# A change to a kernel

A Trainium2 kernel in raw Bass. Each change is traced through the code before it is run; then its result is given, and at the end why.

## The inputs

From the reference program:

~~~python
kernel_name = 'mk_prb_d1_jaxref_r2_97a8f7'
~~~

The reference program's inputs, by name, type and shape:

~~~text
L0_attn_x: float32 [1, 8192, 512]
L0_attn_W_zf: float32 [512, 256]
L0_attn_b_zf: float32 [256]
L0_attn_W_hf: float32 [512, 256]
L0_attn_b_hf: float32 [256]
L0_attn_W_zs: float32 [512, 256]
L0_attn_b_zs: float32 [256]
L0_attn_W_hs: float32 [512, 256]
L0_attn_b_hs: float32 [256]
L0_attn_W_g: float32 [512, 512]
L0_attn_b_g: float32 [512]
L0_ffn_Ws1: float32 [512, 256]
L0_ffn_Ws2: float32 [256, 512]
L0_ffn_W1: float32 [8, 512, 256]
L0_ffn_W2: float32 [8, 256, 512]
L0_ffn_Wr: float32 [512, 8]
~~~

## The kernel

This version passes the check below. Parts that the changes do not touch are left out, as marked.

~~~python
from contextlib import ExitStack
import concourse.bass as bass
from concourse import mybir
F32 = mybir.dt.float32
F32R = mybir.dt.float32r
I32 = mybir.dt.int32
ALU = mybir.AluOpType
ACT = mybir.ActivationFunctionType
AX_X = mybir.AxisListType.X
P = 128
TOK = 512
SB = TOK // P
EPS = 1e-5
def minlstm_gated_moe_kernel(
    nc, x, w_zf, b_zf, w_hf, b_hf, w_zs, b_zs, w_hs, b_hs, w_g, b_g, w_s1, w_s2, w_e1, w_e2, w_r, out
):
    _, S, D = x.shape
    DF = w_zf.shape[1]
    F = w_s1.shape[1]
    NE = w_r.shape[1]
    NT = S // TOK
    NB = S // P
    K = D // P
    KF = F // P
    assert 2 * DF == D and K == 4 and SB == 4 and KF == 2 and NT % 2 == 0 and S % TOK == 0
    Q = 32
    NQ = P // Q
    G = TOK // Q
    assert D == NQ * P and K == NQ
    NPJ = 6
    PU = 4 * K + KF
    ROUTED_GAP = -16.635532
    SAFE_DIST = 16.5 * 16.5 / D
    NORM_SHARE = 1.0 / 64.0
    x_v = x.rearrange("a (b p) d -> p (a b) d", p=P)
# ... lines 36 to 39 left out
    with ctx:
        def sb(name, shape, dt=F32):
            return ctx.enter_context(nc.sbuf_tensor(name, shape, dt))
        def sem(name):
            return ctx.enter_context(nc.semaphore(name))
# ... lines 45 to 49 left out
        wz_in, w2_in = sb("wz_in", [P, K, D])[:, :, :], sb("w2_in", [P, KF, D])[:, :, :]
        wr_in = sb("wr_in", [P, K, NE])
        x_tok = sb("x_tok", [P, SB, D])
        x_q = sb("x_q", [P, G, P])
# ... lines 54 to 66 left out
        h_hi, h_lo = sb("h_hi", [P, K, TOK], F32R), sb("h_lo", [P, K, TOK], F32R)
        gate = sb("gate", [P, K, TOK])
        relu = sb("relu", [P, KF, TOK])
        hid = sb("hid", [P, KF, TOK])
        hidT_hi, hidT_lo = sb("hidT_hi", [P, KF, TOK], F32R), sb("hidT_lo", [P, KF, TOK], F32R)
        y = sb("y", [P, G, P])
        yT_half = sb("yT_half", [P, 2, G // 2, Q])
        wg_in = gate[:, :, :]
        wh_in = y[:, :, :].rearrange("p (k a) b -> p k (a b)", k=K)
        fb_hid = hid[:, :, :].rearrange("p a (s f) -> p (a s) f", f=F)
        fb_relu_out = relu[:, 0, 0:F]
        w1_in = fb_hid
        bias = sb("bias", [P, 3 * K])
# ... lines 80 to 91 left out
        pj = [ctx.enter_context(nc.psum_tensor(f"pj{i}", [P, TOK], F32)) for i in range(NPJ)]
        tp = [ctx.enter_context(nc.psum_tensor(f"tp{i}", [P, TOK], F32)) for i in range(KF)]
        x0_loaded = [sem(f"x0_loaded{s}") for s in range(SB)]
        x_loaded, xn_moved, xq_loaded = sem("x_loaded"), sem("xn_moved"), sem("xq_loaded")
        bias_loaded = sem("bias_loaded")
        W = ["z", "h", "w1", "g", "w2", "r"]
        w_loaded = {n: sem(f"w_loaded_{n}") for n in W}
# ... lines 99 to 107 left out
        hid_hi_ready, hid_lo_ready = sem("hid_hi_ready"), sem("hid_lo_ready")
        products_done = sem("products_done")
        z_a_ready, zh_ready, scan_done = sem("z_a_ready"), sem("zh_ready"), sem("scan_done")
        h_hi_ready, h_lo_ready = sem("h_hi_ready"), sem("h_lo_ready")
        relu_ready, hid_ready = sem("relu_ready"), sem("hid_ready")
        gate_ready, gated_ready = sem("gate_ready"), sem("gated_ready")
        sum_ready, y_turned, y_ready, y_stored = (
            sem(n) for n in ("sum_ready", "y_turned", "y_ready", "y_stored"))
        out_turned, plus_x_ready = sem("out_turned"), sem("plus_x_ready")
        bound_step, dist_summed, flag_ready = sem("bound_step"), sem("dist_summed"), sem("flag_ready")
        Z_H, FFN1 = 0, 2 * K
        GATE = [10, 11, 13, 15]
        OUT = [12, 14, 16, 17]
        FFN1_DONE = FFN1 + KF
        def pj_bank(u):
            return pj[u % NPJ]
        def reached(eng, semaphore, value):
            if not (isinstance(value, int) and value <= 0):
                eng.wait_ge(semaphore, value)
        def tiles(eng, one_tile):
            one_tile(0, 0)
            with eng.Fori(0, NT // 2 - 1) as i:
                one_tile(2 * i + 1, 1)
                one_tile(2 * i + 2, 0)
            one_tile(NT - 1, 1, last=True)
# ... lines 133 to 136 left out
        fb_hid_turned, fb_hidT_ready, fb_y_done, fb_y_added = (
            sem(n) for n in ("fb_hid_turned", "fb_hidT_ready", "fb_y_done", "fb_y_added"))
        fb_routed, fb_route = sem("fb_routed"), sem("fb_route")
        fb_w1, fb_w2 = wz_in[:, :, 0:F], w2_in[:, :, :]
        fb_xT, fb_hidT = h, zh
        fb_y = y[:, :, :].rearrange("p (s a) b -> p s (a b)", s=SB)
        def load_rows(eng, dst, w, semaphore):
            rows = w.rearrange("(q j r) f -> q r j f", q=NQ, j=K)
            for q in range(NQ):
                eng.dma_start(dst[q * Q:(q + 1) * Q, :, :], rows[q]).then_inc(semaphore, 16)
        def columns(w, k, m):
            return w[:, k, m * P:(m + 1) * P]
        def loaded(w_in, m):
            return w_in.rearrange("p k (q m c) -> p k m q c", m=K, q=NQ)[:, :, m, :, :]
        def chunk(w, m):
            return w[:, :, m * P:(m + 1) * P].rearrange("p k (q c) -> p k q c", q=NQ)
        W_IN = {"z": (wz_in, wz_hi, wz_lo), "h": (wh_in, wh_hi, wh_lo), "g": (wg_in, wg_hi, wg_lo),
                "w2": (w2_in, w2_hi, w2_lo)}
        def feats(m):
            return slice(m * Q, (m + 1) * Q)
        def out_order(last):
            return ((10, 11, 12, 13), tuple(range(14, 14 + 2 * K))) if last else (GATE, OUT)
        def last_bank(half, m):
            return (tp[0], tp[1], pj_bank(GATE[2]), pj_bank(GATE[3]))[m] if half else pj_bank(OUT[m])
        block = ctx.enter_context(nc.Block())
        @block.sync
        def _(sp):
            def load_quad(t):
                for q in range(NQ):
                    sp.dma_start(x_q[q * Q:(q + 1) * Q, :, :], x_quad[q, :, bass.ts(t, G), :]).then_inc(xq_loaded, 16)
            def move_xn(t):
                sp.wait_ge(xn_ready, SB * t + SB)
                sp.wait_ge(xT_ready, K * t)
                xn_by_group = xn_q[:, :, :].rearrange("p (s i) j -> p s i j", i=NQ)
                for q in range(NQ):
                    for i in range(NQ):
                        sp.dma_start(xn_by_group[q * Q:(q + 1) * Q, :, i, :],
                                     x_tok[i * Q:(i + 1) * Q, :, q * P:(q + 1) * P]).then_inc(xn_moved, 16)
            def load_tok(t):
                sp.wait_ge(xn_moved, 16 * NQ * NQ * (t - 1))
                sp.dma_start(x_tok[:, :, :], x_v[:, bass.ts(t, SB), :]).then_inc(x_loaded, 16)
            def store(t):
                sp.wait_ge(y_ready, K * t + K)
                for q in range(NQ):
                    sp.dma_start(out_quad[q, :, bass.ts(t, G), :],
                                 y[q * Q:(q + 1) * Q, :, :]).then_inc(y_stored, 16)
            for s in range(SB - 1):
                sp.dma_start(x_tok[:, s, :], x_v[:, s, :]).then_inc(x0_loaded[s], 16)
            load_rows(sp, wz_in[:, :, 0:DF], w_zf, w_loaded["z"])
            load_rows(sp, wz_in[:, :, DF:D], w_zs, w_loaded["z"])
            sp.dma_start(x_tok[:, SB - 1, :], x_v[:, SB - 1, :]).then_inc(x0_loaded[SB - 1], 16)
            load_rows(sp, wh_in[:, :, 0:DF], w_hf, w_loaded["h"])
            load_rows(sp, wh_in[:, :, DF:D], w_hs, w_loaded["h"])
            load_rows(sp, w1_in, w_s1, w_loaded["w1"])
            sp.wait_ge(xn_ready, SB)
            sp.dma_start(x_tok[:, :, :], x_v[:, SB:2 * SB, :]).then_inc(x_loaded, 16)
            load_rows(sp, wg_in, w_g, w_loaded["g"])
            sp.dma_start(w2_in, w_s2.rearrange("(k p) f -> p k f", p=P)).then_inc(w_loaded["w2"], 16)
            sp.dma_start(wr_in[:, :, :], w_r.rearrange("(k p) e -> p k e", p=P)).then_inc(w_loaded["r"], 16)
            load_quad(0)
            move_xn(1)
            load_tok(2)
            with sp.Fori(1, NT - 2) as t:
# ... lines 200 to 203 left out
            store(NT - 3)
            load_quad(NT - 2)
            move_xn(NT - 1)
            store(NT - 2)
            load_quad(NT - 1)
            for half in range(2):
                sp.wait_ge(y_ready, K * (NT - 1) + (half + 1) * K)
                for q in range(2):
                    g = slice(half * (G // 2), (half + 1) * (G // 2))
                    sp.dma_start(out_quad[q, :, (NT - 1) * G:NT * G, :][:, g, :],
                                 y[q * Q:(q + 1) * Q, g, :]).then_inc(y_stored, 16)
            sp.wait_ge(flag_ready, 1)
            routed = sp.value_load(flag[0:1, 0:1])
            sp.wait_ge(y_stored, 16 * NQ * (NT + 1))
            with sp.If(routed > 0):
                with sp.Fori(0, NT) as t:
                    sp.wait_ge(y_stored, t * 16 + 16 * NQ * (NT + 1))
                    sp.dma_start(x_tok[:, :, :], x_v[:, bass.ts(t, SB), :]).then_inc(fb_loaded, 16)
                    sp.dma_start(fb_y, out_v[:, bass.ts(t, SB), :]).then_inc(fb_loaded, 16)
                    with sp.Fori(0, NE) as e:
# ... lines 224 to 226 left out
                    sp.wait_ge(fb_y_added, (t + 1) * (NE * SB) + 1)
                    sp.dma_start(out_v[:, bass.ts(t, SB), :], fb_y).then_inc(y_stored, 16)
                sp.wait_ge(y_stored, 16 * NQ * (NT + 1) + 16 * NT)
        @block.gpsimd
        def _(pool):
            pool.memset(ident[:, :], 0.0).then_inc(ident_zeroed, 1)
            pool.memset(minus_half[:, :], -0.5).then_inc(const_ready, 1)
            pool.memset(ones[:, :], 1.0).then_inc(const_ready, 1)
            pool.wait_ge(ident_zeroed, 1)
            pool.affine_select(out=ident[:, :], in_=ident[:, :], compare_op=ALU.not_equal, fill=1.0,
                               base=0, pattern=[[-1, P]], channel_multiplier=1).then_inc(ident_ready, 1)
            pool.memset(bias_rows[:, :, :], 0.0).then_inc(bias_zeroed, 1)
            pool.wait_ge(bias_zeroed, 1)
            for part, b, row in ((0, b_zf, 0), (0, b_zs, 8), (0, b_hf, 16), (0, b_hs, 24), (1, b_g, 0)):
                n = b.shape[0] // Q
                pool.dma_start(bias_rows[row:row + n, part, :], b.rearrange("(n c) -> n c", c=Q)).then_inc(bias_loaded, 16)
            def inverse_std(t):
                pool.wait_ge(var_eps_ready, t + SB)
                pool.tensor_tensor(mean_rstd[:, :, 1], var_eps[:, :], minus_half[:, :], ALU.pow).then_inc(rstd_ready, 1)
            pool.wait_ge(const_ready, 2)
            for s in range(SB):
                pool.wait_ge(var_eps_ready, s + 1)
                pool.tensor_tensor(mean_rstd[:, s, 1:2], var_eps[:, s:s + 1], minus_half[:, s:s + 1],
                                   ALU.pow).then_inc(rstd_ready, 1)
            pool.wait_ge(bias_turned, 1)
            by_kind = bias_cols[:, 0:3 * K * NQ].rearrange("c (v q m) -> c v q m", v=3, q=NQ)
            for q in range(NQ):
                pool.tensor_copy(bias[q * Q:(q + 1) * Q, :].rearrange("c (v m) -> c v m", v=3),
                                 by_kind[:, :, q, :]).then_inc(bias_spread, 1)
            pool.wait_ge(bias_spread, NQ)
            pool.tensor_scalar(neg_bz[:, :], bias[:, 0:K], -1.0, None, ALU.mult).then_inc(neg_bz_ready, 1)
            inverse_std(1)
            with pool.Fori(2, NT) as t:
                inverse_std(t)
        @block.scalar
        def _(act):
            act.preload_act_table(ACT.Sigmoid)
            def split_hi(n, m, loads=NQ):
                full, hi, _ = W_IN[n]
                act.wait_ge(w_loaded[n], 16 * loads)
                act.activation(chunk(hi, m), loaded(full, m), ACT.Copy).then_inc(w_hi[n], 1)
            def xT_hi_part(t, k):
                act.wait_ge(xT_ready, K * t + k + 1)
                reached(act, products_done, PU * t - PU + FFN1_DONE)
                act.activation(xT_hi[:, k, :], xT[:, k, :], ACT.Copy).then_inc(xT_hi_ready, 1)
            def x0T_hi_part(s):
                act.wait_ge(xT_ready, s + 1)
                act.activation(xT_hi[:, :, s * P:(s + 1) * P], pj[s + 1][:, :].rearrange("p (k r) -> p k r", k=K),
                               ACT.Copy).then_inc(xT_hi_ready, 1)
            def hid_hi_part(t, f):
                act.wait_ge(hid_ready, KF * t + f + 1)
                act.activation(hidT_hi[:, f, :], hid[:, f, :], ACT.Copy).then_inc(hid_hi_ready, 1)
            x0T_hi_part(0)
            x0T_hi_part(1)
            split_hi("z", 0, loads=2 * NQ)
            split_hi("h", 0, loads=2 * NQ)
            x0T_hi_part(2)
            x0T_hi_part(3)
            split_hi("z", 1, loads=2 * NQ)
            split_hi("h", 1, loads=2 * NQ)
            def one_tile(t, parity, last=False):
                first = isinstance(t, int) and t == 0
                gate_order, _ = out_order(last)
                for c in range(K):
                    act.wait_ge(products_done, PU * t + 2 * c + 1)
                    reached(act, scan_done, K * t + c - 1)
                    if first and c == 0:
                        act.wait_ge(neg_bz_ready, 1)
                    u = pj_bank(Z_H + 2 * c)
                    act.activation(z[:, c % 2, :], u[:, :], ACT.Sigmoid, bias=bias[:, c:c + 1]).then_inc(z_a_ready, 1)
                    act.activation(a[:, c % 2, :], u[:, :], ACT.Sigmoid, bias=neg_bz[:, c:c + 1], scale=-1.0).then_inc(z_a_ready, 1)
                    if c:
                        hi_part(t, c - 1)
                    if first and c < 2:
                        split_hi("z", c + 2, loads=2 * NQ)
                        split_hi("h", c + 2, loads=2 * NQ)
                    if first and c == 2:
                        act.wait_ge(w_loaded["w1"], 16 * NQ)
                        for f in range(KF):
                            cols = slice(f * P, (f + 1) * P)
                            act.activation(w1_hi[:, :, cols], w1_in[:, :, cols], ACT.Copy).then_inc(w_hi["w1"], 1)
                    if first and c == 3:
                        for m in range(K):
                            split_hi("g", m)
                for f in range(KF):
                    act.wait_ge(products_done, PU * t + FFN1 + f + 1)
                    reached(act, hid_ready, KF * t - KF + f + 1)
                    act.activation(relu[:, f, :], pj_bank(FFN1 + f)[:, :], ACT.Relu).then_inc(relu_ready, 1)
                    if f == 0:
                        hi_part(t, K - 1)
                for f in range(KF):
                    hid_hi_part(t, f)
                if first:
                    for m in range(K):
                        split_hi("w2", m, loads=1)
                for m in range(K):
                    act.wait_ge(products_done, PU * t + gate_order[m] + 1)
                    if m == 0:
                        reached(act, y_turned, K * t)
                    if first and m == 0:
                        act.wait_ge(w_ready["g"], K)
                    act.activation(gate[:, m, :], pj_bank(GATE[m])[:, :], ACT.Sigmoid,
                                   bias=bias[:, 2 * K + m:2 * K + m + 1]).then_inc(gate_ready, 1)
                    if not last:
                        xT_hi_part(t + 1, m)
                if last:
                    for half in range(2):
                        act.wait_ge(y_ready, K * t + (half + 1) * K)
                        for q in range(2, NQ):
                            g = slice(half * (G // 2), (half + 1) * (G // 2))
                            act.dma_start(out_quad[q, :, (NT - 1) * G:NT * G, :][:, g, :],
                                          y[q * Q:(q + 1) * Q, g, :]).then_inc(y_stored, 16)
            def hi_part(t, c):
                act.wait_ge(scan_done, K * t + c + 1)
                act.activation(h_hi[:, c, :], h[:, c, :], ACT.Copy).then_inc(h_hi_ready, 1)
            tiles(act, one_tile)
        @block.vector
        def _(dve):
            def ln_stats(t):
                reached(dve, x_loaded, 16 * t)
                reached(dve, mean_var_ready, SB * t)
                for s in range(SB):
                    dve.bn_stats(stats[:, s, :], x_tok[:, s, :]).then_inc(stats_ready, 1)
            def ln_stats_done(t):
                dve.wait_ge(stats_ready, SB * t + SB)
                reached(dve, ln_kept, t)
                reached(dve, xn_ready, SB * t)
            def ln_mean_var(t):
                for s in range(SB):
                    dve.bn_aggr(mean_rstd[:, s, :], stats[:, s, :]).then_inc(mean_var_ready, 1)
                dve.wait_ge(mean_var_ready, SB * t + SB)
                dve.tensor_scalar(var_eps[:, :], mean_rstd[:, :, 1], EPS, None, ALU.add).then_inc(var_eps_ready, 1)
            def keep_mean_rstd(t):
                dve.tensor_copy(mean_rstd_all[:, bass.ts(t, SB), :], mean_rstd[:, :, :]).then_inc(ln_kept, 1)
            def ln_apply(t):
                dve.wait_ge(rstd_ready, t + SB)
                keep_mean_rstd(t)
                for s in range(SB):
                    dve.tensor_scalar(x_tok[:, s, :], x_tok[:, s, :], mean_rstd[:, s, 0:1], mean_rstd[:, s, 1:2],
                                      ALU.subtract, ALU.mult).then_inc(xn_ready, 1)
            def turn_x(t, j):
                dve.wait_ge(xn_moved, 16 * NQ * NQ * t)
                reached(dve, xT_lo_ready, K * t - K + j + 1)
                dve.transpose(xT[:, j, :].rearrange("p (g r) -> p g r", r=Q),
                              xn_q[:, :, feats(j)]).then_inc(xT_ready, 1)
            def xT_lo_part(t, k):
                dve.wait_ge(xT_hi_ready, K * t + k + 1)
                dve.tensor_tensor(xT_lo[:, k, :], xT[:, k, :], xT_hi[:, k, :].bitcast(F32),
                                  ALU.subtract).then_inc(xT_lo_ready, 1)
            def x0_stats(s):
                dve.wait_ge(x0_loaded[s], 16)
                dve.bn_stats(stats[:, s, :], x_tok[:, s, :]).then_inc(stats_ready, 1)
                dve.wait_ge(stats_ready, s + 1)
                dve.bn_aggr(mean_rstd[:, s, :], stats[:, s, :]).then_inc(mean_var_ready, 1)
                dve.wait_ge(mean_var_ready, s + 1)
                dve.tensor_scalar(var_eps[:, s:s + 1], mean_rstd[:, s, 1:2], EPS, None, ALU.add).then_inc(var_eps_ready, 1)
            def x0_apply(s):
                dve.wait_ge(rstd_ready, s + 1)
                dve.tensor_scalar(xn_0[:, s, :].rearrange("p (k q c) -> p q k c", k=K, q=NQ),
                                  x_tok[:, s, :].rearrange("p (q k c) -> p q k c", k=K, q=NQ),
                                  mean_rstd[:, s, 0:1], mean_rstd[:, s, 1:2],
                                  ALU.subtract, ALU.mult).then_inc(xn_ready, 1)
            def x0T_lo_part(s):
                dve.wait_ge(xT_hi_ready, s + 1)
                tok = slice(s * P, (s + 1) * P)
                dve.tensor_tensor(xT_lo[:, :, tok], pj[s + 1][:, :].rearrange("p (k r) -> p k r", k=K),
                                  xT_hi[:, :, tok].bitcast(F32), ALU.subtract).then_inc(xT_lo_ready, 1)
            def split_lo(n, m):
                full, hi, lo = W_IN[n]
                dve.wait_ge(w_hi[n], m + 1)
                dve.tensor_tensor(chunk(lo, m), loaded(full, m), chunk(hi, m).bitcast(F32),
                                  ALU.subtract).then_inc(w_ready[n], 1)
            def split_lo_w1(f):
                cols = slice(f * P, (f + 1) * P)
                dve.wait_ge(w_hi["w1"], f + 1)
                dve.tensor_tensor(w1_lo[:, :, cols], w1_in[:, :, cols], w1_hi[:, :, cols].bitcast(F32),
                                  ALU.subtract).then_inc(w_ready["w1"], 1)
            def hid_lo_part(t, f):
                dve.wait_ge(hid_hi_ready, KF * t + f + 1)
                dve.tensor_tensor(hidT_lo[:, f, :], hid[:, f, :], hidT_hi[:, f, :].bitcast(F32),
                                  ALU.subtract).then_inc(hid_lo_ready, 1)
            def routing_bound():
                wr_i = wr_in[:, :, :].rearrange("p k (i a) -> p k i a", a=1).to_broadcast([P, K, NE, NE])
                wr_j = wr_in[:, :, :].rearrange("p k (a j) -> p k a j", a=1).to_broadcast([P, K, NE, NE])
                dve.wait_ge(w_loaded["r"], 16)
                dve.tensor_tensor(pair[:, :, :, 0:NE], wr_i, wr_j, ALU.subtract).then_inc(bound_step, 1)
                dve.tensor_scalar(pair[:, :, :, NE], wr_in[:, :, :], NORM_SHARE, None, ALU.mult).then_inc(bound_step, 1)
                dve.wait_ge(bound_step, 2)
                dve.tensor_tensor(pair_sq[:, :, :, :], pair[:, :, :, :], pair[:, :, :, :], ALU.mult).then_inc(bound_step, 1)
                dve.wait_ge(bound_step, 3)
                dve.tensor_reduce(dist[:, :], pair_sq[:, :, :, :].rearrange("p k i j -> p (i j) k"),
                                  AX_X, ALU.add).then_inc(bound_step, 1)
            def routing_flag():
                dve.wait_ge(dist_summed, 1)
                dve.tensor_reduce(far[:, :], tp[0][0:1, 0:NE * (NE + 1)], AX_X, ALU.max).then_inc(bound_step, 1)
                dve.wait_ge(bound_step, 5)
                dve.tensor_scalar(safe[:, :], far[:, :], SAFE_DIST, None, ALU.is_lt).then_inc(bound_step, 1)
                dve.wait_ge(bound_step, 6)
                dve.tensor_scalar(flag[:, :], safe[:, :], -1.0, 1.0, ALU.mult, ALU.add).then_inc(flag_ready, 1)
            def lo_part(t, c):
                dve.wait_ge(h_hi_ready, K * t + c + 1)
                dve.tensor_tensor(h_lo[:, c, :], h[:, c, :], h_hi[:, c, :].bitcast(F32),
                                  ALU.subtract).then_inc(h_lo_ready, 1)
            def one_tile(t, parity, last=False):
                first = isinstance(t, int) and t == 0
                _, out_index = out_order(last)
                for c in range(K):
                    if first and c < 3:
                        split_lo("z", c + 1)
                    if first and c == 3:
                        split_lo_w1(0)
                    dve.wait_ge(z_a_ready, 2 * (K * t + c) + 1)
                    dve.wait_ge(products_done, PU * t + 2 * c + 2)
                    reached(dve, scan_done, K * t + c - 1)
                    dve.scalar_tensor_tensor(zh[:, c % 2, :], pj_bank(Z_H + 2 * c + 1)[:, :], bias[:, K + c:K + c + 1],
                                             z[:, c % 2, :], ALU.add, ALU.mult).then_inc(zh_ready, 1)
                    if c:
                        lo_part(t, c - 1)
                    elif not last:
                        ln_stats(t + 1)
                    else:
                        routing_bound()
                    dve.wait_ge(z_a_ready, 2 * (K * t + c) + 2)
                    dve.wait_ge(zh_ready, K * t + c + 1)
                    reached(dve, gated_ready, K * t)
                    if c == 0 and not last:
                        ln_stats_done(t + 1)
                    dve.tensor_tensor_scan(h[:, c, :], a[:, c % 2, :], zh[:, c % 2, :],
                                           0.0 if first else h[:, c, TOK - 1:TOK],
                                           ALU.mult, ALU.add).then_inc(scan_done, 1)
                    if not last:
                        if c == 0:
                            ln_mean_var(t + 1)
                        if c == 1:
                            ln_apply(t + 1)
                    if first and c < 3:
                        split_lo("h", c + 1)
                    if first and c == 3:
                        split_lo_w1(1)
                        split_lo("g", 0)
                        split_lo("g", 1)
                if first:
                    dve.wait_ge(w_ready["w1"], KF)
                for f in range(KF):
                    dve.wait_ge(relu_ready, KF * t + f + 1)
                    dve.tensor_tensor(hid[:, f, :], pj_bank(FFN1 + f)[:, :], relu[:, f, :], ALU.mult).then_inc(hid_ready, 1)
                    if f == 0:
                        lo_part(t, K - 1)
# ... lines 475 to 477 left out
                if last:
                    routing_flag()
                def gated(m):
                    dve.wait_ge(gate_ready, K * t + m + 1)
                    dve.tensor_tensor(gate[:, m, :], gate[:, m, :], h[:, m, :], ALU.mult).then_inc(gated_ready, 1)
                def plus_ffn(m):
                    dve.wait_ge(products_done, PU * t + out_index[m] + 1)
                    dve.wait_ge(gated_ready, K * t + m + 1)
                    dve.tensor_tensor(gate[:, m, :], pj_bank(OUT[m])[:, :], gate[:, m, :], ALU.add).then_inc(sum_ready, 1)
                def turn_y(m):
                    if m == 0:
                        reached(dve, y_stored, 16 * NQ * t)
                    dve.wait_ge(sum_ready, K * t + m + 1)
                    dve.transpose(y[:, :, feats(m)], gate[:, m, :].rearrange("p (g r) -> p g r", r=Q)).then_inc(y_turned, 1)
                def plus_x(m):
                    if m == 0:
                        dve.wait_ge(xq_loaded, 16 * NQ * (t + 1))
                    dve.wait_ge(y_turned, K * t + m + 1)
                    dve.tensor_tensor(y[:, :, feats(m)], y[:, :, feats(m)], x_q[:, :, feats(m)], ALU.add).then_inc(y_ready, 1)
                def next_x(turns, split):
                    if not last:
                        for j in turns:
                            turn_x(t + 1, j)
                        for k in split:
                            xT_lo_part(t + 1, k)
                def turn_half(m, half):
                    g = slice(half * (G // 2), (half + 1) * (G // 2))
                    tok = slice(half * (TOK // 2), (half + 1) * (TOK // 2))
                    dve.wait_ge(products_done, PU * t + out_index[half * K + m] + 1)
                    dve.transpose(yT_half[:, m % 2, :, :],
                                  last_bank(half, m)[:, tok].rearrange("p (g r) -> p g r", r=Q)).then_inc(out_turned, 1)
                    dve.wait_ge(out_turned, half * K + m + 1)
                    dve.tensor_tensor(y[:, g, feats(m)], y[:, g, feats(m)], yT_half[:, m % 2, :, :], ALU.add).then_inc(y_ready, 1)
                if last:
                    for f in range(KF):
                        hid_lo_part(t, f)
                    for m in range(K):
                        gated(m)
                        dve.wait_ge(gated_ready, K * t + m + 1)
                        if m == 0:
                            dve.wait_ge(y_stored, 16 * NQ * t)
                        dve.transpose(y[:, :, feats(m)], gate[:, m, :].rearrange("p (g r) -> p g r", r=Q)).then_inc(y_turned, 1)
                        if m == 0:
                            dve.wait_ge(xq_loaded, 16 * NQ * (t + 1))
                        dve.wait_ge(y_turned, K * t + m + 1)
                        dve.tensor_tensor(y[:, :, feats(m)], y[:, :, feats(m)], x_q[:, :, feats(m)], ALU.add).then_inc(plus_x_ready, 1)
                    dve.wait_ge(plus_x_ready, K)
                    for half in range(2):
                        for m in range(K):
                            turn_half(m, half)
                    return
                next_x((0,), ())
                for f in range(KF):
                    hid_lo_part(t, f)
                if first:
                    for m in range(K):
# ... lines 534 to 555 left out
            x0_stats(0)
            x0_stats(1)
            x0_apply(0)
            x0_stats(2)
            x0_apply(1)
            x0T_lo_part(0)
            x0T_lo_part(1)
            split_lo("z", 0)
            x0_stats(3)
            x0_apply(2)
            split_lo("h", 0)
            x0_apply(3)
            dve.wait_ge(bias_loaded, 16 * 5)
            dve.transpose(bias_cols[:, :], bias_rows[:, :, :].rearrange("r a c -> r (a c)")).then_inc(bias_turned, 1)
            x0T_lo_part(2)
            x0T_lo_part(3)
            keep_mean_rstd(0)
            tiles(dve, one_tile)
            dve.wait_ge(flag_ready, 1)
            routed = dve.value_load(flag[0:1, 0:1])
            with dve.If(routed > 0):
                prob_flat = fb_prob[:, :, :].rearrange("p s e -> p (s e)")
                mean_rstd_flat = mean_rstd_all[:, :, :].rearrange("p b v -> p (b v)")
                dve.sem_inc(fb_y_added, 1)
                with dve.Fori(0, NT) as t:
# ... lines 581 to 588 left out
                    dve.wait_ge(fb_routed, t + 1)
                    dve.tensor_copy(fb_logits[:, :, :], tp[0][:, 0:SB * NE].rearrange("p (s e) -> p s e", e=NE)).then_inc(fb_route, 1)
                    for s in range(SB):
                        dve.max(fb_top8[:, s, :], tp[0][:, s * NE:(s + 1) * NE]).then_inc(fb_route, 1)
                    dve.wait_ge(fb_route, t * (SB + 5) + SB + 1)
                    dve.tensor_tensor(fb_gap[:, :], fb_top8[:, :, 1], fb_top8[:, :, 0], ALU.subtract).then_inc(fb_route, 1)
# ... lines 595 to 619 left out
        def _(pe):
            def three(dst, pairs, hook=None):
                for i, (s_hi, s_lo, m_hi, m_lo) in enumerate(pairs):
                    if hook:
                        hook(i)
                    for j, (st, mv) in enumerate(((s_hi, m_hi), (s_lo, m_hi), (s_hi, m_lo))):
                        end = i == len(pairs) - 1 and j == 2
                        mm = pe.matmul(dst, st, mv, start=(i == 0 and j == 0), stop=end)
                return mm
            def keep_busy(n):
                for _ in range(n):
                    pe.transpose(tp[0][:, 0:P], ident[:, :], ident[:, :])
            def one_tile(t, parity, last=False):
# ... lines 633 to 663 left out
                for f in range(KF):
                    if f == 0:
                        pe.wait_ge(z_a_ready, 2 * (K * t + 1) + 2)
                    else:
                        pe.wait_ge(zh_ready, K * t + 2)
                    if first:
                        pe.wait_ge(w_ready["w1"], f + 1)
                    three(pj_bank(FFN1 + f)[:, :],
                          [(columns(w1_hi, k, f), columns(w1_lo, k, f), xT_hi[:, k, :], xT_lo[:, k, :]) for k in range(K)],
                          ).then_inc(products_done, 1)
                if last:
                    pe.wait_ge(bound_step, 4)
                    pe.wait_ge(const_ready, 2)
                    pe.matmul(tp[0][0:1, 0:NE * (NE + 1)], ones[:, :], dist[:, :], start=True, stop=True).then_inc(dist_summed, 1)
                def gate_product(m):
                    if first:
                        pe.wait_ge(w_ready["g"], m + 1)
                    three(pj_bank(GATE[m])[:, :],
                          [(columns(wg_hi, k, m), columns(wg_lo, k, m), h_hi[:, k, :], h_lo[:, k, :]) for k in range(K)],
                          (lambda k: pe.wait_ge(h_lo_ready, K * t + k + 1)) if m == 0 else None,
                          ).then_inc(products_done, 1)
                def out_product(m, bank=None, tok=slice(0, TOK)):
                    bank = bank or pj_bank(OUT[m])
                    if first:
                        pe.wait_ge(w_ready["w2"], m + 1)
                    three(bank[:, tok],
                          [(columns(w2_hi, f, m), columns(w2_lo, f, m), hidT_hi[:, f, tok], hidT_lo[:, f, tok]) for f in range(KF)],
                          ).then_inc(products_done, 1)
                if last:
                    pe.wait_ge(z_a_ready, 2 * (K * t + 2) + 2)
                    gate_product(0)
                    pe.wait_ge(zh_ready, K * t + 3)
                    gate_product(1)
                    pe.wait_ge(zh_ready, K * t + 4)
                    gate_product(2)
                    pe.wait_ge(hid_ready, KF * t + 2)
                    gate_product(3)
                    pe.wait_ge(z_a_ready, 2 * (K * t + 3) + 2)
                    pe.wait_ge(hid_lo_ready, KF * t + KF)
                    for half in range(2):
                        tok = slice(half * (TOK // 2), (half + 1) * (TOK // 2))
                        for m in range(K):
                            if m >= 2:
                                pe.wait_ge(gate_ready, K * t + 2 * half + m - 1)
                            elif half:
                                pe.wait_ge(bound_step, 5)
                            out_product(m, last_bank(half, m), tok)
                    return
                pe.wait_ge(z_a_ready, 2 * (K * t + 2) + 2)
                gate_product(0)
                pe.wait_ge(zh_ready, K * t + 3)
                gate_product(1)
                pe.wait_ge(z_a_ready, 2 * (K * t + 3) + 2)
                pe.wait_ge(hid_lo_ready, KF * t + KF)
                out_product(0)
                pe.wait_ge(zh_ready, K * t + 4)
                gate_product(2)
                pe.wait_ge(hid_ready, KF * t + 1)
                out_product(1)
                pe.wait_ge(hid_ready, KF * t + 2)
                gate_product(3)
                pe.wait_ge(gate_ready, K * t + 1)
                out_product(2)
                pe.wait_ge(gate_ready, K * t + 2)
                out_product(3)
            pe.wait_ge(ident_ready, 1)
            keep_busy(28)
            for s in range(SB):
                pe.wait_ge(xn_ready, s + 1)
                for k in range(K):
                    mm = pe.transpose(pj[s + 1][:, k * P:(k + 1) * P], xn_0[:, s, k * P:(k + 1) * P], ident[:, :])
                mm.then_inc(xT_ready, 1)
                keep_busy(6)
            tiles(pe, one_tile)
            pe.wait_ge(flag_ready, 1)
            routed = pe.value_load(flag[0:1, 0:1])
            with pe.If(routed > 0):
                pe.wait_ge(y_ready, K * (NT + 1))
                pe.sem_inc(fb_y_done, 1)
                with pe.Fori(0, NT) as t:
                    pe.wait_ge(fb_xn_ready, (t + 1) * SB)
                    for k in range(K):
                        for s in range(SB):
                            mm = pe.transpose(pj[k][:, s * P:(s + 1) * P], xn_0[:, s, k * P:(k + 1) * P], ident[:, :])
# ... lines 748 to 773 left out
_INS = ['L0_attn_x', 'L0_attn_W_zf', 'L0_attn_b_zf', 'L0_attn_W_hf', 'L0_attn_b_hf', 'L0_attn_W_zs', 'L0_attn_b_zs',
        'L0_attn_W_hs', 'L0_attn_b_hs', 'L0_attn_W_g', 'L0_attn_b_g', 'L0_ffn_Ws1', 'L0_ffn_Ws2', 'L0_ffn_W1',
        'L0_ffn_W2', 'L0_ffn_Wr']
_OUTS = [((1, 8192, 512), 'float32')]
def kernel(**inputs):
# ... lines 779 to 784 left out
    for name in _INS:
        a = _np.ascontiguousarray(inputs[name])
        arrays[f"in_{name}_dram"] = a
        args.append(nc.dram_tensor(f"in_{name}_dram", a.shape, _mybir.dt.from_np(a.dtype), kind="ExternalInput").ap())
    for i, (shape, dtype) in enumerate(_OUTS):
        dt = _mybir.dt.from_np(_np.dtype(dtype))
        args.append(nc.dram_tensor(f"out_{i}_dram", shape, dt, kind="ExternalOutput").ap())
# ... lines 792 to 796 left out
~~~

## The check

Each version is built for the chip and then run in the instruction-level simulator with its race detector on. The run must end, and the outputs must be finite and agree with the reference within bounds. A version can fail by a data race, a semaphore race, a deadlock, NaN or inf, wrong values, a read of memory that it has not written, or a refusal by the build. The simulator fills memory that was never written with NaN and refuses most reads of bytes that still belong to an earlier tile. The race detector takes semaphore waits and drains, with what follows from them, as order. Queue order serves between TensorE's matmuls and transposes, except in the row-tile case below; on another engine it does not order a compute instruction's write after an earlier compute instruction's read, whatever the distance. It also counts as data races, when nothing orders them, two engines on one PSUM bank and 32-partition quadrant, reads included; two matmuls from different row tiles of one tiling mode into one bank and quadrant; and two Pool instructions in which different Q7 cores both read or both write the same 16 partitions, the cores being counted from each operand's start partition. A wait on an engine's compute instruction covers its earlier compute instructions. Most reads of SBUF or PSUM bytes last written under another tensor's name are refused, padding included.

## Change 1, to the kernel above

~~~diff
--- before.py
+++ after.py
@@ -70,7 +70,7 @@
         hid = sb("hid", [P, KF, TOK])
         hidT_hi, hidT_lo = sb("hidT_hi", [P, KF, TOK], F32R), sb("hidT_lo", [P, KF, TOK], F32R)
         y = sb("y", [P, G, P])
-        yT_half = sb("yT_half", [P, 2, G // 2, Q])
+        yT = sb("yT", [P, 2, G, Q])
         wg_in = gate[:, :, :]
         wh_in = y[:, :, :].rearrange("p (k a) b -> p k (a b)", k=K)
         fb_hid = hid[:, :, :].rearrange("p a (s f) -> p (a s) f", f=F)
@@ -140,9 +140,9 @@
         fb_w1, fb_w2 = wz_in[:, :, 0:F], w2_in[:, :, :]
         fb_xT, fb_hidT = h, zh
         fb_y = y[:, :, :].rearrange("p (s a) b -> p s (a b)", s=SB)
-        def load_rows(eng, dst, w, semaphore):
+        def load_rows(eng, dst, w, semaphore, quarters=range(4)):
             rows = w.rearrange("(q j r) f -> q r j f", q=NQ, j=K)
-            for q in range(NQ):
+            for q in quarters:
                 eng.dma_start(dst[q * Q:(q + 1) * Q, :, :], rows[q]).then_inc(semaphore, 16)
         def columns(w, k, m):
             return w[:, k, m * P:(m + 1) * P]
@@ -154,10 +154,13 @@
                 "w2": (w2_in, w2_hi, w2_lo)}
         def feats(m):
             return slice(m * Q, (m + 1) * Q)
-        def out_order(last):
-            return ((10, 11, 12, 13), tuple(range(14, 14 + 2 * K))) if last else (GATE, OUT)
-        def last_bank(half, m):
-            return (tp[0], tp[1], pj_bank(GATE[2]), pj_bank(GATE[3]))[m] if half else pj_bank(OUT[m])
+        LAST_HALVES = (PU, PU + 1)
+        def half_groups(half):
+            return slice(half * (G // 2), (half + 1) * (G // 2))
+        def half_tokens(half):
+            return slice(half * (TOK // 2), (half + 1) * (TOK // 2))
+        def last_bank(half):
+            return tp[1] if half else pj_bank(OUT[K - 1])
         block = ctx.enter_context(nc.Block())
         @block.sync
         def _(sp):
@@ -180,16 +183,15 @@
                 for q in range(NQ):
                     sp.dma_start(out_quad[q, :, bass.ts(t, G), :],
                                  y[q * Q:(q + 1) * Q, :, :]).then_inc(y_stored, 16)
-            for s in range(SB - 1):
+            for s in range(2):
                 sp.dma_start(x_tok[:, s, :], x_v[:, s, :]).then_inc(x0_loaded[s], 16)
-            load_rows(sp, wz_in[:, :, 0:DF], w_zf, w_loaded["z"])
-            load_rows(sp, wz_in[:, :, DF:D], w_zs, w_loaded["z"])
-            sp.dma_start(x_tok[:, SB - 1, :], x_v[:, SB - 1, :]).then_inc(x0_loaded[SB - 1], 16)
-            load_rows(sp, wh_in[:, :, 0:DF], w_hf, w_loaded["h"])
-            load_rows(sp, wh_in[:, :, DF:D], w_hs, w_loaded["h"])
-            load_rows(sp, w1_in, w_s1, w_loaded["w1"])
+            load_rows(sp, wz_in[:, :, 0:DF], w_zf, w_loaded["z"], (0, 1))
+            load_rows(sp, wz_in[:, :, DF:D], w_zs, w_loaded["z"], (0, 1))
+            load_rows(sp, wh_in[:, :, 0:DF], w_hf, w_loaded["h"], (0, 1))
+            load_rows(sp, wh_in[:, :, DF:D], w_hs, w_loaded["h"], (0, 1))
             sp.wait_ge(xn_ready, SB)
             sp.dma_start(x_tok[:, :, :], x_v[:, SB:2 * SB, :]).then_inc(x_loaded, 16)
+            load_rows(sp, w1_in, w_s1, w_loaded["w1"])
             load_rows(sp, wg_in, w_g, w_loaded["g"])
             sp.dma_start(w2_in, w_s2.rearrange("(k p) f -> p k f", p=P)).then_inc(w_loaded["w2"], 16)
             sp.dma_start(wr_in[:, :, :], w_r.rearrange("(k p) e -> p k e", p=P)).then_inc(w_loaded["r"], 16)
@@ -207,9 +209,9 @@
             store(NT - 2)
             load_quad(NT - 1)
             for half in range(2):
-                sp.wait_ge(y_ready, K * (NT - 1) + (half + 1) * K)
+                sp.wait_ge(y_ready, K * (NT - 1) + K + half)
+                g = half_groups(half)
                 for q in range(2):
-                    g = slice(half * (G // 2), (half + 1) * (G // 2))
                     sp.dma_start(out_quad[q, :, (NT - 1) * G:NT * G, :][:, g, :],
                                  y[q * Q:(q + 1) * Q, g, :]).then_inc(y_stored, 16)
             sp.wait_ge(flag_ready, 1)
@@ -260,6 +262,12 @@
                 inverse_std(t)
         @block.scalar
         def _(act):
+            for s in range(2, SB):
+                act.dma_start(x_tok[:, s, :], x_v[:, s, :]).then_inc(x0_loaded[s], 16)
+            load_rows(act, wz_in[:, :, 0:DF], w_zf, w_loaded["z"], (2, 3))
+            load_rows(act, wz_in[:, :, DF:D], w_zs, w_loaded["z"], (2, 3))
+            load_rows(act, wh_in[:, :, 0:DF], w_hf, w_loaded["h"], (2, 3))
+            load_rows(act, wh_in[:, :, DF:D], w_hs, w_loaded["h"], (2, 3))
             act.preload_act_table(ACT.Sigmoid)
             def split_hi(n, m, loads=NQ):
                 full, hi, _ = W_IN[n]
@@ -279,14 +287,13 @@
             x0T_hi_part(0)
             x0T_hi_part(1)
             split_hi("z", 0, loads=2 * NQ)
+            x0T_hi_part(2)
             split_hi("h", 0, loads=2 * NQ)
-            x0T_hi_part(2)
             x0T_hi_part(3)
             split_hi("z", 1, loads=2 * NQ)
             split_hi("h", 1, loads=2 * NQ)
             def one_tile(t, parity, last=False):
                 first = isinstance(t, int) and t == 0
-                gate_order, _ = out_order(last)
                 for c in range(K):
                     act.wait_ge(products_done, PU * t + 2 * c + 1)
                     reached(act, scan_done, K * t + c - 1)
@@ -320,7 +327,7 @@
                     for m in range(K):
                         split_hi("w2", m, loads=1)
                 for m in range(K):
-                    act.wait_ge(products_done, PU * t + gate_order[m] + 1)
+                    act.wait_ge(products_done, PU * t + GATE[m] + 1)
                     if m == 0:
                         reached(act, y_turned, K * t)
                     if first and m == 0:
@@ -331,9 +338,9 @@
                         xT_hi_part(t + 1, m)
                 if last:
                     for half in range(2):
-                        act.wait_ge(y_ready, K * t + (half + 1) * K)
+                        act.wait_ge(y_ready, K * t + K + half)
+                        g = half_groups(half)
                         for q in range(2, NQ):
-                            g = slice(half * (G // 2), (half + 1) * (G // 2))
                             act.dma_start(out_quad[q, :, (NT - 1) * G:NT * G, :][:, g, :],
                                           y[q * Q:(q + 1) * Q, g, :]).then_inc(y_stored, 16)
             def hi_part(t, c):
@@ -429,12 +436,13 @@
                                   ALU.subtract).then_inc(h_lo_ready, 1)
             def one_tile(t, parity, last=False):
                 first = isinstance(t, int) and t == 0
-                _, out_index = out_order(last)
                 for c in range(K):
                     if first and c < 3:
                         split_lo("z", c + 1)
+                        split_lo("h", c + 1)
                     if first and c == 3:
                         split_lo_w1(0)
+                        split_lo_w1(1)
                     dve.wait_ge(z_a_ready, 2 * (K * t + c) + 1)
                     dve.wait_ge(products_done, PU * t + 2 * c + 2)
                     reached(dve, scan_done, K * t + c - 1)
@@ -459,10 +467,7 @@
                             ln_mean_var(t + 1)
                         if c == 1:
                             ln_apply(t + 1)
-                    if first and c < 3:
-                        split_lo("h", c + 1)
                     if first and c == 3:
-                        split_lo_w1(1)
                         split_lo("g", 0)
                         split_lo("g", 1)
                 if first:
@@ -481,7 +486,7 @@
                     dve.wait_ge(gate_ready, K * t + m + 1)
                     dve.tensor_tensor(gate[:, m, :], gate[:, m, :], h[:, m, :], ALU.mult).then_inc(gated_ready, 1)
                 def plus_ffn(m):
-                    dve.wait_ge(products_done, PU * t + out_index[m] + 1)
+                    dve.wait_ge(products_done, PU * t + OUT[m] + 1)
                     dve.wait_ge(gated_ready, K * t + m + 1)
                     dve.tensor_tensor(gate[:, m, :], pj_bank(OUT[m])[:, :], gate[:, m, :], ALU.add).then_inc(sum_ready, 1)
                 def turn_y(m):
@@ -500,31 +505,45 @@
                             turn_x(t + 1, j)
                         for k in split:
                             xT_lo_part(t + 1, k)
-                def turn_half(m, half):
-                    g = slice(half * (G // 2), (half + 1) * (G // 2))
-                    tok = slice(half * (TOK // 2), (half + 1) * (TOK // 2))
-                    dve.wait_ge(products_done, PU * t + out_index[half * K + m] + 1)
-                    dve.transpose(yT_half[:, m % 2, :, :],
-                                  last_bank(half, m)[:, tok].rearrange("p (g r) -> p g r", r=Q)).then_inc(out_turned, 1)
-                    dve.wait_ge(out_turned, half * K + m + 1)
-                    dve.tensor_tensor(y[:, g, feats(m)], y[:, g, feats(m)], yT_half[:, m % 2, :, :], ALU.add).then_inc(y_ready, 1)
+                def turn_gated(m):
+                    gated(m)
+                    dve.wait_ge(gated_ready, K * t + m + 1)
+                    if m == 0:
+                        dve.wait_ge(y_stored, 16 * NQ * t)
+                    dve.transpose(y[:, :, feats(m)], gate[:, m, :].rearrange("p (g r) -> p g r", r=Q)).then_inc(y_turned, 1)
+                    if m == 0:
+                        dve.wait_ge(xq_loaded, 16 * NQ * (t + 1))
+                    dve.wait_ge(y_turned, K * t + m + 1)
+                    dve.tensor_tensor(y[:, :, feats(m)], y[:, :, feats(m)], x_q[:, :, feats(m)], ALU.add).then_inc(plus_x_ready, 1)
+                def turn_out(m):
+                    dve.wait_ge(products_done, PU * t + OUT[m] + 1)
+                    dve.transpose(yT[:, m % 2, :, :], pj_bank(OUT[m])[:, :].rearrange("p (g r) -> p g r", r=Q)).then_inc(out_turned, 1)
+                    dve.wait_ge(out_turned, m + 1)
+                    dve.wait_ge(plus_x_ready, m + 1)
+                    dve.tensor_tensor(y[:, :, feats(m)], y[:, :, feats(m)], yT[:, m % 2, :, :], ALU.add).then_inc(y_ready, 1)
+                def turn_out_half(half):
+                    m = K - 1
+                    dve.wait_ge(products_done, PU * t + LAST_HALVES[half])
+                    if half == 0:
+                        dve.wait_ge(y_ready, K * t + 2)
+                    dve.transpose(yT[:, m % 2, half_groups(half), :],
+                                  last_bank(half)[:, half_tokens(half)].rearrange("p (g r) -> p g r", r=Q)).then_inc(out_turned, 1)
+                    dve.wait_ge(out_turned, K + half)
+                    dve.wait_ge(plus_x_ready, K)
+                    dve.tensor_tensor(y[:, half_groups(half), feats(m)], y[:, half_groups(half), feats(m)],
+                                      yT[:, m % 2, half_groups(half), :], ALU.add).then_inc(y_ready, 1)
                 if last:
                     for f in range(KF):
                         hid_lo_part(t, f)
-                    for m in range(K):
-                        gated(m)
-                        dve.wait_ge(gated_ready, K * t + m + 1)
-                        if m == 0:
-                            dve.wait_ge(y_stored, 16 * NQ * t)
-                        dve.transpose(y[:, :, feats(m)], gate[:, m, :].rearrange("p (g r) -> p g r", r=Q)).then_inc(y_turned, 1)
-                        if m == 0:
-                            dve.wait_ge(xq_loaded, 16 * NQ * (t + 1))
-                        dve.wait_ge(y_turned, K * t + m + 1)
-                        dve.tensor_tensor(y[:, :, feats(m)], y[:, :, feats(m)], x_q[:, :, feats(m)], ALU.add).then_inc(plus_x_ready, 1)
-                    dve.wait_ge(plus_x_ready, K)
+                    turn_gated(0)
+                    turn_gated(1)
+                    turn_out(0)
+                    turn_gated(2)
+                    turn_out(1)
+                    turn_gated(3)
+                    turn_out(2)
                     for half in range(2):
-                        for m in range(K):
-                            turn_half(m, half)
+                        turn_out_half(half)
                     return
                 next_x((0,), ())
                 for f in range(KF):
@@ -559,16 +578,16 @@
             x0_stats(2)
             x0_apply(1)
             x0T_lo_part(0)
-            x0T_lo_part(1)
-            split_lo("z", 0)
             x0_stats(3)
             x0_apply(2)
+            x0T_lo_part(1)
+            x0_apply(3)
+            split_lo("z", 0)
+            x0T_lo_part(2)
             split_lo("h", 0)
-            x0_apply(3)
+            x0T_lo_part(3)
             dve.wait_ge(bias_loaded, 16 * 5)
             dve.transpose(bias_cols[:, :], bias_rows[:, :, :].rearrange("r a c -> r (a c)")).then_inc(bias_turned, 1)
-            x0T_lo_part(2)
-            x0T_lo_part(3)
             keep_mean_rstd(0)
             tiles(dve, one_tile)
             dve.wait_ge(flag_ready, 1)
@@ -689,26 +708,6 @@
                     three(bank[:, tok],
                           [(columns(w2_hi, f, m), columns(w2_lo, f, m), hidT_hi[:, f, tok], hidT_lo[:, f, tok]) for f in range(KF)],
                           ).then_inc(products_done, 1)
-                if last:
-                    pe.wait_ge(z_a_ready, 2 * (K * t + 2) + 2)
-                    gate_product(0)
-                    pe.wait_ge(zh_ready, K * t + 3)
-                    gate_product(1)
-                    pe.wait_ge(zh_ready, K * t + 4)
-                    gate_product(2)
-                    pe.wait_ge(hid_ready, KF * t + 2)
-                    gate_product(3)
-                    pe.wait_ge(z_a_ready, 2 * (K * t + 3) + 2)
-                    pe.wait_ge(hid_lo_ready, KF * t + KF)
-                    for half in range(2):
-                        tok = slice(half * (TOK // 2), (half + 1) * (TOK // 2))
-                        for m in range(K):
-                            if m >= 2:
-                                pe.wait_ge(gate_ready, K * t + 2 * half + m - 1)
-                            elif half:
-                                pe.wait_ge(bound_step, 5)
-                            out_product(m, last_bank(half, m), tok)
-                    return
                 pe.wait_ge(z_a_ready, 2 * (K * t + 2) + 2)
                 gate_product(0)
                 pe.wait_ge(zh_ready, K * t + 3)
@@ -725,20 +724,26 @@
                 pe.wait_ge(gate_ready, K * t + 1)
                 out_product(2)
                 pe.wait_ge(gate_ready, K * t + 2)
-                out_product(3)
+                if not last:
+                    out_product(3)
+                else:
+                    for half in range(2):
+                        if half:
+                            pe.wait_ge(bound_step, 5)
+                        out_product(3, last_bank(half), half_tokens(half))
             pe.wait_ge(ident_ready, 1)
-            keep_busy(28)
-            for s in range(SB):
+            keep_busy(24)
+            for s, filler in enumerate((8, 14, 6, 4)):
                 pe.wait_ge(xn_ready, s + 1)
                 for k in range(K):
                     mm = pe.transpose(pj[s + 1][:, k * P:(k + 1) * P], xn_0[:, s, k * P:(k + 1) * P], ident[:, :])
                 mm.then_inc(xT_ready, 1)
-                keep_busy(6)
+                keep_busy(filler)
             tiles(pe, one_tile)
             pe.wait_ge(flag_ready, 1)
             routed = pe.value_load(flag[0:1, 0:1])
             with pe.If(routed > 0):
-                pe.wait_ge(y_ready, K * (NT + 1))
+                pe.wait_ge(y_ready, K * NT + 1)
                 pe.sem_inc(fb_y_done, 1)
                 with pe.Fori(0, NT) as t:
                     pe.wait_ge(fb_xn_ready, (t + 1) * SB)
~~~

### Trace

1. Hunks in order.
 - `yT_half` [P,2,8,32] becomes `yT` [P,2,16,32].
 - `load_rows` gains `quarters`.
 - `out_order` goes; `LAST_HALVES` = (18, 19), `half_groups` and `half_tokens` come; `last_bank(half)` is pj[5] or `tp[1]`.
 - SP loads x slices 0 and 1 and quarters 0, 1 of z and h; `w1` moves behind `xn_ready`.
 - SP and ACT final stores wait on `y_ready` at K*t+K+half.
 - ACT issues x slices 2, 3 and quarters 2, 3; `x0T_hi_part(2)` moves before `split_hi("h", 0)`; the gate wait uses `GATE[m]`.
 - DVE: `split_lo("h", c+1)` and `split_lo_w1(1)` move up; the last tile becomes `turn_gated`, `turn_out`, `turn_out_half`; startup is reordered.
 - PE: the last tile uses the common sequence with `out_product(3)` in halves; fillers change; the fallback waits for `y_ready` K*NT+1.

2. Constants: K=4, KF=2, PU=18, G=16, NPJ=6, NT=16 (8192/512).

3. Space. `yT` takes 2·16·32·4 = 4096 bytes per partition against 2048 before. Several `sb` lines are left out, so no total can be formed. The growth is 2 KiB, while aliases such as `wg_in = gate[:, :, :]` hint at a fairly full SBUF. This stays as a small open risk.

4. Load counts. z: SP issues 2+2 DMAs, ACT 2+2, eight in all, 128 increments; `split_hi(..., loads=2 * NQ)` waits for 128. h is the same. Could increments from two queues make the wait ambiguous? 128 is the full total, so no subset reaches it. The Trainium skill's DMA page warns that partial values prove nothing; no wait here takes a partial value. `x0_loaded[s]` has one DMA each.

5. SP's later `x_tok[:, :, :]` load overwrites slices that ACT loaded. It sits behind `sp.wait_ge(xn_ready, SB)`; `xn_ready` 4 comes from `x0_apply(3)`, whose chain includes all four `x0_loaded` waits. Both the write-after-write and the write-after-read are ordered.

6. Startup for a cycle. ACT order: hi 0, hi 1, z0, hi 2, h0, hi 3, z1, h1. DVE order: apply 0, apply 1, lo 0, stats 3, apply 2, lo 1, apply 3, lo z0, lo 2, lo h0, lo 3.
 `x0T_lo_part(0)` needs `xT_hi_ready` 1, which needs PE's transpose after `xn_ready` 1: available. lo 1 needs apply 1: available. lo z0 needs ACT past hi 1 and the z loads: available. lo 2 needs hi 2, apply 2: done. lo h0 follows hi 2 on ACT. lo 3 needs apply 3: done before. Stats stay in order 0, 1, 2, 3, so `stats_ready` s+1 and `mean_var_ready` s+1 still match. No cycle.

7. Banks at startup. DVE and ACT read pj[s+1] with the same s one after the other through `xT_hi_ready`; PE writes later banks. Does PE begin tile 0 in pj[1] too early? The first product's waits are left out (633 to 663). In both orders `x0T_lo_part(3)` is the last lo increment; nothing printed is weakened. Filler transposes write only `tp[0]`, from PE, with no reader at that time.

8. First tile on DVE. c=0: lo z1, h1 need ACT's pre-loop splits. c=1: lo z2, h2 need ACT's c=0 splits, which follow two sigmoids needing `products_done` 1 and `neg_bz_ready`; the bias turn on DVE precedes the tile. c=2: z3, h3 need ACT c=1, where `hi_part(t, 0)` waits `scan_done` 1, issued by DVE at c=0. c=3: both w1 splits come from ACT c=2, after `scan_done` 2, issued at DVE c=1; the w1 load waits only for `xn_ready` 4. No dependency points forward.

9. Did the moved `split_lo("h")` waits guard LN buffers? `ln_stats` waits `mean_var_ready`; `ln_stats_done` waits `stats_ready`, `ln_kept` and `xn_ready`; `ln_mean_var` waits its own aggregation; `ln_apply` waits `rstd_ready`. Each hazard has its own wait.

10. Product numbers, last tile: z/h 0 to 7, FFN 8, 9, gate0 10, gate1 11, out0 12, gate2 13, out1 14, gate3 15, out2 16, out3 halves 17 and 18. `LAST_HALVES` waits 18t+18 and 18t+19: exact. `GATE` and `OUT` match for ACT and DVE.

11. Bank reuse, last tile. gate0 into pj[4] after z c=2 (`z_a_ready`); gate1 pj[5] after `zh_ready` K*t+3; out0 pj[0] after `z_a_ready` for c=3; gate2 pj[1] after `zh_ready` K*t+4; out1 pj[2] after `hid_ready` 1; gate3 pj[3] after `hid_ready` 2; out2 pj[4] after `gate_ready` 1; out3 half 0 pj[5] after `gate_ready` 2. Half 1 goes to `tp[1]`, so DVE reading pj[5] never meets PE in one bank. No printed line reads or writes `tp[1]` nearby. Its wait on `bound_step` 5 comes from `routing_flag`, which DVE runs before any turn, so it cannot deadlock.

12. Last tile deadlock. `hid_lo_part` needs ACT's `hid_hi_part`, ahead of the gates; PE out0 needs hid_lo, DVE does it first. `turn_gated(0)`, `(1)` need gates 10, 11; `turn_out(0)` product 12; `turn_gated(2)` product 13; and so on in PE's own order. PE's later waits are on ACT's gates only, plus `bound_step`. It drains.

13. `yT` slots: m=0 and 2 use slot 0, m=1 and 3 slot 1. Is the transpose for m=2 ordered after the add that read slot 0 for m=0? DVE queue order alone would not serve. In between, `turn_gated(2)` waits `gated_ready` K*t+3, whose increment is on an instruction later than that add, and a wait covers earlier instructions of the engine. For m=3, `dve.wait_ge(y_ready, K * t + 2)` names the m=1 add directly. Half 1 writes groups 8 to 15, disjoint from half 0.

14. Reads of `yT`: `out_turned` gets 1, 2, 3, then 4, 5; waits are m+1 and K+half, i.e. 4 and 5. Exact. `plus_x_ready` m+1 precedes each update of y, in order 0, 1, 2, 3. The removed `plus_x_ready` K reappears as m+1 and K.

15. `y_ready`: 4t before the tile, then three adds, then two halves: 4t+5. The store of half 0 waits 4t+4, which includes three full features and the first half of the fourth; half 1 waits 4t+5. The half 1 add touches other groups than the DMA of half 0 reads. The fallback wait K*NT+1 = 4·15+5 = 65: equal to the total. `y_stored` stays NQ·16·(NT+1).

16. Operands: `transpose` from PSUM fp32 into SBUF [P,16,32] views, one PSUM input, as the half form was. The halves of a [P,512] bank are 256-column slices. Removed names `out_order`, `gate_order`, `out_index`, `turn_half`, `yT_half` have no remaining printed use. Fallback lines are partly left out; nothing printed there depends on the lowered `products_done` total.

17. Weighing: no fault is established. The riskiest new access is the reuse of `yT` slot 0 by `turn_out(2)`, closed by the `gated_ready` wait in `turn_gated(2)`. Residual risk lies in the space growth and unseen lines. The forecast is a pass.

Verdict before the run: it passes the check (chance of passing: 85 in 100).

### Result

The version passed the check. It also gave the right result on a Trainium2 chip.

## Why change 1 passed

A near version failed with a data race:

~~~text
PsumBankConflict: PSUM bank conflict (core 0): DVE READ(pj5) and the earlier PE WRITE(pj5) both use PSUM bank 5, partitions 0-31, and nothing orders them: the earlier instruction is PE instruction #3169 and engine DVE is only synchronized with PE instructions through #3163.
Prior Instruction I-2757 :  PE Matmult out=[dt.float32@pj5_set:[[512, 128], [1, 256]]] in=[dt.float32r@hidT_lo_set+512:[[1024, 128], [1, 256]], dt.float32r@w2_hi_set+896:[[1024, 128], [1, 128]]] start_tensor_calc=False stop_tensor_calc=True tile_size=(128, 128) tile_position=(0, 0)  update:S[products_done]++1
[cut]
~~~

From that version to this one:

~~~diff
--- before.py
+++ after.py
@@ -155,5 +155,5 @@
         def feats(m):
             return slice(m * Q, (m + 1) * Q)
-        LAST_HALVES = (PU - 1, PU)
+        LAST_HALVES = (PU, PU + 1)
         def half_groups(half):
             return slice(half * (G // 2), (half + 1) * (G // 2))
~~~

The easiest place to break is the product count in the last tile. The projection, FFN and gate products and output products 0 to 2 take indices 0 to 16, so output product 2, the last of them, brings `products_done` to 18t+17; the two halves of output product 3 bring it to 18t+18 and 18t+19. `turn_out_half` waits on `PU * t + LAST_HALVES[half]`, and with `LAST_HALVES = (PU, PU + 1)` and PU = 18 these are exactly the counts that follow each half.

The near version had `(PU - 1, PU)`: half 0 waited for 18t+17, already met by output product 2. The message names that pair: DVE reads pj5 while the PE write from `w2_hi_set+896` and `hidT_lo_set+512` (f = 1, m = 3, 256 columns) is unordered. DVE is synchronized through PE instruction #3163 and the write is #3169; the gap of 6 equals KF·3 matmuls, one product. Its half 1 would likewise wait for half 0's count before reading `tp[1]` (not run).

The deciding rule is the checker's, seen in the message: two engines on one bank and quadrant need an order. The Trainium skill's PSUM page says the chip does not arbitrate such accesses. Once half 0 is awaited, half 1 goes to `tp[1]`, so PE leaves pj5 alone.

The trace in hindsight. The forecast was right. Step 10 decided it: "18t+18 and 18t+19: exact" is the count the near version missed by one, and step 11 adds the separate bank for half 1.

Step 12 has one false phrase: "PE's later waits are on ACT's gates only, plus `bound_step`". After `out_product(0)` PE also waits on `zh_ready` K·t+4 and `hid_ready` KF·t+1 and KF·t+2, which DVE increments; those DVE instructions all precede its `hid_lo_part`, so there is still no cycle.

The pass settles the space doubt in step 3, where `sb` lines are left out, and that of step 7, which rested partly on the unprinted opening of PE's `one_tile`.

To carry over. When a product is split into halves that each increment a running counter, recount the value after each half and check that every consumer waits for the count following its own half, not the count before it.
